# Semaphore thresholds of the layer-norm pass between the two layers rebased on initial leads, so that one count serves all these waits of a chunk

A Trainium2 kernel in raw Bass, reviewed for correctness before it was run.

## The reference

~~~python
import numpy as np
import jax
import jax.numpy as jnp
def _softmax(x, axis=-1):
    return jax.nn.softmax(x, axis=axis)
def _gelu(x):
    return jax.nn.gelu(x, approximate=True)
def _silu(x):
    return jax.nn.silu(x)
def _sigmoid(x):
    return jax.nn.sigmoid(x)
def _layernorm(x, axis=-1, eps=1e-05):
    m = jnp.mean(x, axis=axis, keepdims=True)
    v = jnp.var(x, axis=axis, keepdims=True)
    return (x - m) / jnp.sqrt(v + eps)
def _scatter_add(tgt, idx, src, axis=0):
    return tgt.at[idx].add(src)
def _segment_sum(src, seg, n):
    return jax.ops.segment_sum(src, seg, n)
kernel_name = 'mk_gnn_resnorm_d2_gnn_r8_ebab64'
def setup_inputs(seed: int=0):
    np.random.seed(seed)
    _w = jnp.asarray
    def _rec_inputs():
        import jax
        import jax.numpy as jnp
        _gk = jax.random.key(seed)
        x = -0.0001006 + 1 * jax.random.normal(jax.random.fold_in(_gk, 1), (12500, 96), jnp.float32)
        src = jax.random.randint(jax.random.fold_in(_gk, 2), (200000,), 0, 12500, jnp.int32)
        dst = jax.random.randint(jax.random.fold_in(_gk, 3), (200000,), 0, 12500, jnp.int32)
        _o = jnp.argsort(dst, stable=True)
        src = src[_o]
        dst = dst[_o]
        edge_attr_17 = jax.random.uniform(jax.random.fold_in(_gk, 11), (200000, 17), jnp.float32, 0.0, 1)
        edge_attr_32 = 0.000196303 + 1.00016 * jax.random.normal(jax.random.fold_in(_gk, 12), (200000, 32), jnp.float32)
        return (x, src, dst, edge_attr_17, edge_attr_32)
    x, src, dst, edge_attr_17, edge_attr_32 = _rec_inputs()
    def _L0_gnn_setup():
        import jax, jax.numpy as jnp
        import numpy as np
        N_NODES = 6250
        N_EDGES = 100000
        IN_DIM = 96
        OUT_DIM = 96
        EDGE_DIM = 32
        BN_EPS = 1e-05
        key = jax.random.key(seed)
        ks = jax.random.split(key, 12)
        x = jax.random.normal(ks[0], (N_NODES, IN_DIM), dtype=jnp.float32)
        edge_index = jax.random.randint(ks[1], (2, N_EDGES), 0, N_NODES, dtype=jnp.int64)
        edge_attr = jax.random.normal(ks[2], (N_EDGES, EDGE_DIM), dtype=jnp.float32)
        We = jax.random.normal(ks[3], (EDGE_DIM, IN_DIM), dtype=jnp.float32) / np.sqrt(EDGE_DIM)
        be = jnp.zeros((IN_DIM,), dtype=jnp.float32)
        W1 = jax.random.normal(ks[4], (IN_DIM, OUT_DIM), dtype=jnp.float32) / np.sqrt(IN_DIM)
        b1 = jnp.zeros((OUT_DIM,), dtype=jnp.float32)
        W2 = jax.random.normal(ks[5], (OUT_DIM, OUT_DIM), dtype=jnp.float32) / np.sqrt(OUT_DIM)
        b2 = jnp.zeros((OUT_DIM,), dtype=jnp.float32)
        gamma = jnp.ones((OUT_DIM,), dtype=jnp.float32)
        beta = jnp.zeros((OUT_DIM,), dtype=jnp.float32)
        return {'x': x, 'edge_index': edge_index, 'edge_attr': edge_attr, 'We': We, 'be': be, 'W1': W1, 'b1': b1, 'W2': W2, 'b2': b2, 'gamma': gamma, 'beta': beta}
    _L0_gnn_all = _L0_gnn_setup()
    _L0_gnn_in = {k: v for k, v in _L0_gnn_all.items() if k in ('We', 'be', 'W1', 'b1', 'W2', 'b2', 'gamma', 'beta')}
    del _L0_gnn_all
    def _L1_gnn_setup():
        import jax, jax.numpy as jnp
        import numpy as np
        N = 6250
        E = 100000
        D = 96
        ED = 17
        key = jax.random.key(seed)
        ks = jax.random.split(key, 12)
        x = jax.random.normal(ks[0], (N, D), dtype=jnp.float32)
        edge_index = jax.random.randint(ks[1], (2, E), 0, N, dtype=jnp.int64)
        edge_attr = jax.random.uniform(ks[2], (E, ED), dtype=jnp.float32)
        s = 1.0 / np.sqrt(ED)
        W1 = jax.random.uniform(ks[3], (D, ED), jnp.float32, -s, s)
        b1 = jax.random.uniform(ks[4], (D,), jnp.float32, -s, s)
        s = 1.0 / np.sqrt(D)
        W2 = jax.random.uniform(ks[5], (D, D), jnp.float32, -s, s)
        b2 = jax.random.uniform(ks[6], (D,), jnp.float32, -s, s)
        Ws = jax.random.uniform(ks[7], (D, D), jnp.float32, -s, s)
        bs = jax.random.uniform(ks[8], (D,), jnp.float32, -s, s)
        Wn = jax.random.uniform(ks[9], (D, D), jnp.float32, -s, s)
        bn = jax.random.uniform(ks[10], (D,), jnp.float32, -s, s)
        return {'x': x, 'edge_index': edge_index, 'edge_attr': edge_attr, 'W1': W1, 'b1': b1, 'W2': W2, 'b2': b2, 'Ws': Ws, 'bs': bs, 'Wn': Wn, 'bn': bn}
    _L1_gnn_all = _L1_gnn_setup()
    _L1_gnn_in = {k: v for k, v in _L1_gnn_all.items() if k in ('W1', 'b1', 'W2', 'b2', 'Ws', 'bs', 'Wn', 'bn')}
    del _L1_gnn_all
    return {'x': x, 'src': src, 'dst': dst, 'edge_attr_17': edge_attr_17, 'edge_attr_32': edge_attr_32, 'L0_gnn_We': _L0_gnn_in['We'], 'L0_gnn_be': _L0_gnn_in['be'], 'L0_gnn_W1': _L0_gnn_in['W1'], 'L0_gnn_b1': _L0_gnn_in['b1'], 'L0_gnn_W2': _L0_gnn_in['W2'], 'L0_gnn_b2': _L0_gnn_in['b2'], 'L0_gnn_gamma': _L0_gnn_in['gamma'], 'L0_gnn_beta': _L0_gnn_in['beta'], 'L1_gnn_W1': _L1_gnn_in['W1'], 'L1_gnn_b1': _L1_gnn_in['b1'], 'L1_gnn_W2': _L1_gnn_in['W2'], 'L1_gnn_b2': _L1_gnn_in['b2'], 'L1_gnn_Ws': _L1_gnn_in['Ws'], 'L1_gnn_bs': _L1_gnn_in['bs'], 'L1_gnn_Wn': _L1_gnn_in['Wn'], 'L1_gnn_bn': _L1_gnn_in['bn']}
def reference(x, src, dst, edge_attr_17, edge_attr_32, L0_gnn_We, L0_gnn_be, L0_gnn_W1, L0_gnn_b1, L0_gnn_W2, L0_gnn_b2, L0_gnn_gamma, L0_gnn_beta, L1_gnn_W1, L1_gnn_b1, L1_gnn_W2, L1_gnn_b2, L1_gnn_Ws, L1_gnn_bs, L1_gnn_Wn, L1_gnn_bn):
    import jax
    import jax.numpy as jnp
    def _L0_gnn_ref(x, edge_index, edge_attr, We, be, W1, b1, W2, b2, gamma, beta):
        import jax, jax.numpy as jnp
        import numpy as np
        N_NODES = 6250
        N_EDGES = 100000
        IN_DIM = 96
        OUT_DIM = 96
        EDGE_DIM = 32
        BN_EPS = 1e-05
        src = edge_index[0]
        dst = edge_index[1]
        msg = jax.nn.relu(x[src] + edge_attr @ We + be)
        aggr = jax.ops.segment_sum(msg, dst, num_segments=x.shape[0])
        h = x + aggr
        h = jax.nn.relu(h @ W1 + b1) @ W2 + b2
        mean = jnp.mean(h, axis=0)
        var = jnp.mean(jnp.square(h - mean), axis=0)
        h = (h - mean) * jax.lax.rsqrt(var + BN_EPS) * gamma + beta
        return jax.nn.relu(h)
    def _L1_gnn_ref(x, edge_index, edge_attr, W1, b1, W2, b2, Ws, bs, Wn, bn):
        import jax, jax.numpy as jnp
        import numpy as np
        N = 6250
        E = 100000
        D = 96
        ED = 17
        src, dst = (edge_index[0], edge_index[1])
        h = jax.nn.relu(edge_attr @ W1.T + b1)
        w = h @ W2.T + b2
        msg = w * x[src]
        agg = jax.ops.segment_sum(msg, dst, num_segments=x.shape[0])
        return jax.nn.relu(x @ Ws.T + bs + agg @ Wn.T + bn)
    edge_index = jnp.stack([src, dst])
    x = _layernorm(x + _L0_gnn_ref(x, edge_index, edge_attr_32, L0_gnn_We, L0_gnn_be, L0_gnn_W1, L0_gnn_b1, L0_gnn_W2, L0_gnn_b2, L0_gnn_gamma, L0_gnn_beta), axis=-1)
    x = _layernorm(x + _L1_gnn_ref(x, edge_index, edge_attr_17, L1_gnn_W1, L1_gnn_b1, L1_gnn_W2, L1_gnn_b2, L1_gnn_Ws, L1_gnn_bs, L1_gnn_Wn, L1_gnn_bn), axis=-1)
    return x
_drawn_inputs = setup_inputs
def setup_inputs(seed=0):
    import zlib
    import numpy as np
    out = dict(_drawn_inputs(seed))
    spreads = {'L0_gnn_be': (0.0, 0.1),
     'L0_gnn_b1': (0.0, 0.8),
     'L0_gnn_b2': (0.0, 0.8),
     'L0_gnn_gamma': (1.0, 0.2),
     'L0_gnn_beta': (0.0, 0.1)}
    factors = {}
    for name, (base, spread) in spreads.items():
        noise = np.random.default_rng([zlib.crc32(name.encode()), seed]).standard_normal(out[name].shape)
        drawn = base * np.exp(spread * noise) if base else spread * noise
        out[name] = jnp.asarray(drawn.astype(out[name].dtype))
    for name, factor in factors.items():
        out[name] = (out[name] * factor).astype(out[name].dtype)
    return out
~~~

## The kernel before

This version passed the check below.

Parts that the change does not touch are left out, as marked.

~~~python
import concourse.bass as bass
from concourse import mybir
from contextlib import ExitStack
def gnn_two_layers_kernel(
    nc: bass.Bass,
    x: bass.AP,
    src: bass.AP,
    dst: bass.AP,
    edge_attr_17: bass.AP,
    edge_attr_32: bass.AP,
    We: bass.AP,
    be: bass.AP,
    W1: bass.AP,
    b1: bass.AP,
    W2: bass.AP,
    b2: bass.AP,
    gamma: bass.AP,
    beta: bass.AP,
    V1T: bass.AP,
    c1: bass.AP,
    V2T: bass.AP,
    c2: bass.AP,
# ... lines 23 to 27 left out
):
# ... lines 29 to 32 left out
    ALU = mybir.AluOpType
    ACT = mybir.ActivationFunctionType
    AX = mybir.AxisListType
    ds = bass.ds
    P = 128
    N, D = x.shape
    E, F0 = edge_attr_32.shape
    F1 = edge_attr_17.shape[1]
    TILES = 8
    HALF = TILES // 2
    BLOCK = P * TILES
    BLOCKS = -(-E // BLOCK)
    RING = 4
    ROUNDS = BLOCKS // RING
    assert ROUNDS * RING == BLOCKS
    WINDOW = 96
    META = 12
    SHARED = (BLOCKS * BLOCK - E) // TILES
    EPS = 1e-5
    KN = 4
    PN = 125
    CHUNK = KN * PN
    CHUNKS = N // CHUNK
    CHUNK_ROUNDS = CHUNKS // RING
    assert CHUNKS * CHUNK == N and CHUNKS == CHUNK_ROUNDS * RING + 1
    SPLIT = 112
    BLK_A = P
    BLK_B = BLOCKS - BLK_A
    ea_rows = [edge_attr_32.rearrange("(r j) f -> r (j f)", j=TILES),
               edge_attr_17.rearrange("(r j) f -> r (j f)", j=TILES)]
    EA_LAST = E // TILES - P
    x1 = nc.dram_tensor("x1_rows", (N, D), f32).ap()
    ctx = ExitStack()
    with ctx:
        def sb(name, shape, dt=f32):
            return ctx.enter_context(nc.sbuf_tensor(name, shape, dt))
        def sem(name):
            return ctx.enter_context(nc.semaphore(name))
# ... lines 71 to 137 left out
        bank = [ctx.enter_context(nc.psum_tensor(f"bank{n}", [P, 512], f32)) for n in range(8)]
# ... lines 139 to 198 left out
        z_ready = sem("z_ready")
        row_made = sem("row_made")
        y_ready = sem("y_ready")
        lnst_ready = sem("lnst_ready")
        lnmv_ready = sem("lnmv_ready")
        lnsd_ready = sem("lnsd_ready")
        lnrs_ready = sem("lnrs_ready")
        lnnb_ready = sem("lnnb_ready")
        yn_ready = sem("yn_ready")
        stored = [sem(f"stored{n}") for n in range(RING)]
        WEIGHT_DMAS = 3 * HALF + 4 + 2 + 7
        STORES = [32 * len(range(n, CHUNKS, RING)) for n in range(RING)]
        IDX_GROUPS = [(n, j0) for n in range(4) for j0 in (0, HALF)]
        SHIFTS = [1 << n for n in range((ROUNDS - 1).bit_length())]
        PASSED_SET = 2 * len(SHIFTS) + 2
        META_DUE = 2 * RING
        def each_chunk(eng, body):
# ... lines 216 to 220 left out
            body(CHUNKS - 1, 0)
        def chunk_reuse(eng, semaphore, c, slots=2):
            if not (isinstance(c, int) and c < slots):
                eng.wait_ge(semaphore, c - (slots - 1))
# ... lines 225 to 243 left out
                return self.eng.snap(self.table[-1], min_val=0, max_val=CHUNKS)
            def next_chunk(self):
                return self.eng.snap(self.chunk, min_val=0, max_val=CHUNKS)
            def due_chunk(self):
                return self.eng.snap(self.chunk, min_val=0, max_val=CHUNKS - 1)
            def chunk_done(self):
                self.eng.reg_add(self.chunk, self.chunk, 1)
            def next_far(self):
                self.eng.reg_add(self.far, self.far, 1)
                return self.eng.snap(self.far, min_val=1)
        def chunk_cols(c):
            return ds(c * CHUNK, CHUNK)
        block = ctx.enter_context(nc.Block())
        @block.sync
        def _(sp):
            def rows_of(table):
                return table.rearrange("(q k) f -> q (k f)", k=KN)
            def load_chunk(tile, table, c, semaphore):
                rows = rows_of(table)
                sp.dma_start(tile[0:SPLIT, :], rows[ds(c * PN, SPLIT), :]).then_inc(semaphore, 16)
                sp.dma_start(tile[SPLIT:PN, :], rows[ds(c * PN + SPLIT, PN - SPLIT), :]).then_inc(semaphore, 16)
            def store_chunk(table, c, tile, semaphore):
                rows = rows_of(table)
                sp.dma_start(rows[ds(c * PN, SPLIT), :], tile[0:SPLIT, :]).then_inc(semaphore, 16)
                sp.dma_start(rows[ds(c * PN + SPLIT, PN - SPLIT), :], tile[SPLIT:PN, :]).then_inc(semaphore, 16)
            sp.dma_start(idx[:, :, :], src[0:RING * BLOCK].rearrange("(u p j) -> p u j", p=P, j=TILES)).then_inc(first_idx_in, 16)
            full = (BLOCKS - 1 - BLK_A) // 16 * 16
            for n, (a, tA, tB) in enumerate([(src, raw[0], raw[1]), (dst, raw[2], raw[3])]):
                v = a[0:(BLOCKS - 1) * BLOCK].rearrange("(b e) -> b e", e=BLOCK)
                sp.dma_start(tA, v[0:BLK_A, :]).then_inc(idx_rows_in[2 * n], 16)
                sp.dma_start(tB[0:full, :], v[BLK_A:BLK_A + full, :]).then_inc(idx_rows_in[2 * n + 1], 16)
                sp.dma_start(tB[full:BLK_B - 1, :], v[BLK_A + full:BLOCKS - 1, :]).then_inc(idx_rows_in[2 * n + 1], 16)
                sp.dma_start(tB[BLK_B - 1:BLK_B, :],
                             a[E - BLOCK:E].rearrange("(b e) -> b e", e=BLOCK)).then_inc(idx_rows_in[2 * n + 1], 16)
            sp.wait_ge(pads_set, 2)
            for k in range(HALF):
                sp.dma_start(We_diag[k * F0:(k + 1) * F0, k * D:(k + 1) * D], We[:, :]).then_inc(weights_in, 16)
                sp.dma_start(be_left[:, 0, k * D:(k + 1) * D],
                             be.rearrange("(o d) -> o d", o=1).to_broadcast([3, D])).then_inc(weights_in, 16)
                sp.dma_start(V1_pad[k * F1:(k + 1) * F1, k, :], V1T[:, :]).then_inc(weights_in, 16)
            for tile, w in ((W1_s, W1), (W2_s, W2), (Ws_s, WsT), (Wn_s, WnT)):
                sp.dma_start(tile[:, :], w[:, :]).then_inc(weights_in, 16)
            sp.dma_start(V2_s[0:D, :], V2T[:, :]).then_inc(weights_in, 16)
            sp.dma_start(V2_s[D:D + 1, :], c2.rearrange("(o d) -> o d", o=1)).then_inc(weights_in, 16)
            for tile, w in ((b1_c, b1), (b2_c, b2), (gamma_c, gamma), (beta_c, beta), (c1_c, c1), (bs_c, bs), (bn_c, bn)):
                sp.dma_start(tile, w.rearrange("(d o) -> d o", o=1)).then_inc(weights_in, 16)
            rounds = Rounds(sp, "sp", 1)
            stores = sp.alloc_register("sp_stores")
            loaded = sp.alloc_register("sp_loaded")
            def edges(layer, F, table):
                rounds.start_layer()
                sp.reg_mov(stores, 0)
                def load_edges(start, u, s):
                    sp.wait_ge(eaT_made, s + 1)
                    sp.dma_start(ea[:, u, 0:TILES * F], ea_rows[layer][ds(start, P), :]).then_inc(ea_in[u], 16)
                def stored_so_far():
                    return sp.snap(stores, min_val=0, max_val=CHUNKS - 1)
                def store(c):
                    sp.wait_ge(ck_yn_ready, c + 1)
                    store_chunk(out, c, ck_yn, ck_stored)
                    sp.wait_ge(ck_stored, c * 32 + 32)
                    sp.sem_inc(ck_yn_free, 1)
                    sp.reg_add(stores, stores, 1)
                def load(c):
                    sp.wait_ge(ck_out_ready, c + (layer * CHUNKS + 1))
                    load_chunk(ck_rows, table, c, ck_rows_in)
                def one_round(t):
                    for u in range(RING):
                        last = isinstance(t, int) and t == ROUNDS - 1 and u == RING - 1
                        load_edges(EA_LAST if last else t * (RING * P) + u * P, u, t * RING + (u + layer * BLOCKS))
                    if layer == 0 and isinstance(t, int) and t == 0:
                        sp.wait_ge(meta_set, 3)
                    rounds.load(t, META_DUE)
                    sp.reg_mov(loaded, rounds.chunk)
                    with sp.If(rounds.due() >= rounds.next_chunk() + 1):
                        load(rounds.due_chunk())
                        rounds.chunk_done()
                    if layer:
                        store_if_behind()
                def store_if_behind():
                    with sp.If(sp.snap(loaded, min_val=0, max_val=CHUNKS) >= sp.snap(stores, min_val=0, max_val=CHUNKS) + 1):
                        store(stored_so_far())
                one_round(0)
                with sp.Fori(1, ROUNDS - 1) as t:
                    one_round(t)
                one_round(ROUNDS - 1)
                if layer:
                    sp.reg_mov(loaded, rounds.chunk)
                    store_if_behind()
                with sp.If(rounds.next_chunk() < CHUNKS):
                    with sp.Fori(rounds.next_chunk(), CHUNKS) as c:
                        load(c)
                        if layer:
                            store(c)
            edges(0, F0, x)
            def load(c, u):
                chunk_reuse(sp, y_ready, c, RING)
                load_chunk(xr[:, u, :], x, c, xr_in[u])
            def store(c, u):
                sp.wait_ge(yn_ready, c + 1)
                store_chunk(x1, c, yn[:, u, :], stored[u])
            AHEAD = 2 * RING - 1
            for c in range(AHEAD):
                load(c, c % RING)
            with sp.Fori(0, CHUNK_ROUNDS - 2) as t:
                for u in range(RING):
                    load(t * RING + (u + AHEAD), (u + AHEAD) % RING)
                    store(t * RING + u, u)
            for c in range((CHUNK_ROUNDS - 2) * RING, CHUNKS):
                if c + AHEAD < CHUNKS:
                    load(c + AHEAD, (c + AHEAD) % RING)
                store(c, c % RING)
            for n in range(RING):
                sp.wait_ge(stored[n], STORES[n])
            edges(1, F1, x1)
            sp.wait_ge(ck_stored, 32 * CHUNKS)
        @block.gpsimd
        def _(pool):
            nc.gpsimd.memset(ident[:, :], 0.0).then_inc(consts_set, 1)
            pool.wait_ge(consts_set, 1)
            nc.gpsimd.affine_select(out=ident[:, :], in_=ident[:, :], compare_op=ALU.not_equal, fill=1.0,
                                    base=0, pattern=[[-1, P]], channel_multiplier=1).then_inc(consts_set, 1)
            nc.gpsimd.memset(We_diag[:, :], 0.0).then_inc(pads_set, 1)
            nc.gpsimd.memset(V1_pad[:, :, :], 0.0).then_inc(pads_set, 1)
            nc.gpsimd.iota(iota_row[:, :], pattern=[[1, WINDOW]], base=0, channel_multiplier=0,
                           allow_small_or_imprecise_dtypes=True).then_inc(consts_set, 1)
            nc.gpsimd.memset(ones[:, :], 1.0).then_inc(consts_set, 1)
            nc.gpsimd.memset(pick3[:, :], 0.0).then_inc(consts_set, 1)
            nc.gpsimd.memset(be_rows[:, :], 0.0).then_inc(consts_set, 1)
            nc.gpsimd.iota(chunk_end[:, :], pattern=[[0, 1]], base=CHUNK, channel_multiplier=CHUNK,
                           allow_small_or_imprecise_dtypes=True).then_inc(consts_set, 1)
            pool.wait_ge(consts_set, 7)
            nc.gpsimd.memset(pick3[0:3, :], 1.0).then_inc(consts_set, 1)
            pool.wait_ge(consts_set, 8)
            nc.gpsimd.memset(hT[D:D + 1, :], 1.0).then_inc(consts_set, 1)
            pool.wait_ge(consts_set, 9)
            nc.gpsimd.memset(eps_c[:, :], EPS).then_inc(consts_set, 1)
            def gather(layer, table):
                with pool.Fori(0, ROUNDS) as t:
                    for u in range(RING):
                        s = t * RING + (u + layer * BLOCKS)
                        pool.wait_ge(idx_ready, s + 1)
                        pool.wait_ge(agg_made, s + 1)
                        pool.sem_inc(pool_waited, 1)
                        for j in range(TILES):
                            nc.gpsimd.indirect_dma_start(
                                out=g[:, u, j * D:(j + 1) * D], out_offset=None, in_=table[:, :],
                                in_offset=bass.IndirectOffsetOnAxis(ap=idx[:, u, j:j + 1].bitcast(u32), axis=0),
                            ).then_inc(rows_in[u][j // HALF], 16)
            def normalize(c, u):
                pool.wait_ge(lnnb_ready, c + 1)
                if lag(c, RING):
                    pool.wait_ge(stored[u], uses_before(c, u))
                pool.sem_inc(pool_waited, 1)
                for k in range(KN):
                    last = nc.gpsimd.tensor_scalar(yn[:, u, k * D:(k + 1) * D], y[:, u, k * D:(k + 1) * D],
                                                   lnrs[:, u, k:k + 1], lnnb[:, u, k:k + 1], ALU.mult, ALU.add)
                last.then_inc(yn_ready, 1)
            pool.wait_ge(first_idx_in, 16)
            pool.sem_inc(idx_ready, RING)
            gather(0, x)
            each_chunk(pool, normalize)
            for n in range(RING):
                pool.wait_ge(stored[n], STORES[n])
            gather(1, x1)
        @block.tensor
        def _(pe):
            for q in (eaT_made, eaT_ready, h_made, hT_ready, feat_made, joined, msg_ready, rel_set,
                      onehot_ready, agg_made, agg_added):
                pe.sem_inc(q, RING)
            for q in (ck_mid_made, ck_mid_ready, ck_out_made, ck_out_ready, ck_yn_free):
                pe.sem_inc(q, 1)
            pe.wait_ge(consts_set, 2)
            for q, (n, j0) in enumerate(IDX_GROUPS):
                nb = BLK_B if n % 2 else BLK_A
                pe.wait_ge(rows_cast, n + 1)
                if q >= 6:
                    pe.wait_ge(idx_taken, q - 5)
                for k in range(HALF):
                    last = nc.tensor.transpose(bank[2 + q % 6][:, k * P:k * P + nb],
                                               rowsf[0:nb, n, :].rearrange("b (p j) -> b j p", j=TILES)[:, j0 + k, :],
                                               ident[0:nb, 0:nb])
                last.then_inc(idx_turned, 1)
            pe.wait_ge(diag_set, 4)
            pe.wait_ge(consts_set, 10)
            pe.wait_ge(idx_taken, 3)
            for t in range(2):
                nc.tensor.matmul(bank[4][:, t * P * 2:t * P * 2 + BLK_A], ones[:, :], diag[:, 2 * t, :], start=True, stop=True)
                last = nc.tensor.matmul(bank[4][:, t * P * 2 + BLK_A:t * P * 2 + BLOCKS], ones[0:BLK_B, :],
                                        diag[0:BLK_B, 2 * t + 1, 0:BLK_B], start=True, stop=True)
            last.then_inc(idx_turned, 1)
            pe.wait_ge(least_set, PASSED_SET)
            nc.tensor.matmul(bank[1][:, 0:ROUNDS], ones[0:CHUNKS, :], passed[:, :], start=True, stop=True).then_inc(idx_turned, 1)
            pe.wait_ge(weights_in, 16 * WEIGHT_DMAS)
            pe.wait_ge(be_split, 9)
            pe.wait_ge(idx_taken, 9)
            pe.wait_ge(meta_set, 3)
            rounds = Rounds(pe, "pe", META_DUE + 1)
            def turn_edges(u, s, uses, F):
                pe.wait_ge(ea_in[u], uses * 16 + 16)
                pe.wait_ge(eaT_ready, s + RING)
                rows = HALF * F
                for h in range(2):
                    last = nc.tensor.transpose(ps_eaT[0:rows, h * P:(h + 1) * P],
                                               ea[:, u, h * rows:(h + 1) * rows], ident[:, :])
                last.then_inc(eaT_made, 1)
            def features0(b, u, s):
                pe.wait_ge(eaT_ready, s + (RING + 1))
                for h in range(2):
                    pe.wait_ge(joined, s * 2 + (RING + h - 1))
                    nc.tensor.matmul(ps_feat[h][:, 0:HALF * D], pick3[:, :], be_rows[:, :], start=True, stop=False)
                    nc.tensor.matmul(ps_feat[h][:, 0:HALF * D], eaT[:, u % 2, h * P:(h + 1) * P], We_diag[:, :],
                                     start=False, stop=True).then_inc(feat_made, 1)
            def features1(b, u, s):
                pe.wait_ge(eaT_ready, s + (RING + 1))
                for h in range(2):
                    pe.wait_ge(hT_ready, b * 2 + (RING + h - 1))
                    for k in range(HALF):
                        last = nc.tensor.matmul(ps_h[h][0:D, k * P:(k + 1) * P], V1_pad[:, k, :],
                                                eaT[0:HALF * F1, u % 2, h * P:(h + 1) * P], start=True, stop=True)
                    last.then_inc(h_made, 1)
                for h in range(2):
                    pe.wait_ge(hT_ready, b * 2 + (RING + h + 1))
                    pe.wait_ge(joined, s * 2 + (RING + h - 1))
                    for k in range(HALF):
                        j = h * HALF + k
                        last = nc.tensor.matmul(ps_feat[h][:, k * D:(k + 1) * D], hT[:, j * P:(j + 1) * P], V2_s[:, :],
                                                start=True, stop=True)
                    last.then_inc(feat_made, 1)
            def aggregate(u, s, lo, hi, messages_ready):
                def window(of):
                    for j in range(TILES):
                        if j % HALF == 0:
                            messages_ready(s, j // HALF)
                        last = nc.tensor.matmul(ps_agg[0:D, 0:WINDOW], g[:, u, j * D:(j + 1) * D], of[:, j, :],
                                                start=(j == 0), stop=(j == TILES - 1))
                    return last
                with pe.If(hi >= lo + WINDOW):
                    with pe.Fori(lo + WINDOW, hi + 1, WINDOW) as w:
                        pe.wait_ge(far_onehot, rounds.next_far())
                        window(onehot_far).then_inc(far_made, 1)
                    pe.wait_ge(far_added, pe.snap(rounds.far, min_val=1))
                pe.wait_ge(onehot_ready, s + (RING + 1))
                pe.wait_ge(agg_added, s + RING)
                window(onehot).then_inc(agg_made, 1)
            def chunk_turn(layer, n):
                pe.wait_ge(ck_rows_in, n * 32 + 32)
                pe.wait_ge(ck_out_ready, n + 1)
                for k in range(KN):
                    last = nc.tensor.transpose(ps_ck[0:D, k * PN:(k + 1) * PN], ck_rows[:, k * D:(k + 1) * D],
                                               ident[0:PN, 0:PN])
                last.then_inc(ck_turned, 1)
            def chunk_first_product(layer, c, n):
                pe.wait_ge(ck_in_ready, n + 1)
                pe.wait_ge(ck_mid_ready, n + 1)
                to = ps_ck_mid[0:D, 0:CHUNK]
                if layer == 0:
                    nc.tensor.matmul(to, W1_s[:, :], ck_in[:, :], start=True, stop=True).then_inc(ck_mid_made, 1)
                else:
                    nc.tensor.matmul(to, Wn_s[:, :], aggB[:, chunk_cols(c)], start=True, stop=False)
                    nc.tensor.matmul(to, Ws_s[:, :], ck_in[:, :], start=False, stop=True).then_inc(ck_mid_made, 1)
            def chunk_last(layer, n):
                pe.wait_ge(ck_mid_ready, n + 2)
                if layer == 0:
                    nc.tensor.matmul(ps_ck[0:D, 0:CHUNK], W2_s[:, :], ck_mid[:, :], start=True, stop=True).then_inc(ck_out_made, 1)
                else:
                    for k in range(KN):
                        last = nc.tensor.transpose(ps_ck[0:PN, k * D:(k + 1) * D], ck_mid[:, k * PN:(k + 1) * PN],
                                                   ident[0:D, 0:D])
                    last.then_inc(ck_out_made, 1)
            def edges(layer, F, features, messages_ready):
                rounds.start_layer()
# ... lines 516 to 550 left out
            def turn_back(c, u):
                v = u % 2
                pe.wait_ge(z_ready, c + 1)
                chunk_reuse(pe, y_ready, c)
                for k in range(KN):
                    last = nc.tensor.transpose(ps_row[v][0:PN, k * D:(k + 1) * D], z[:, v, k * PN:(k + 1) * PN],
                                               ident[0:D, 0:D])
                last.then_inc(row_made, 1)
            each_chunk(pe, turn_back)
            edges(1, F1, features1, lambda s, h: pe.wait_ge(joined, s * 2 + (RING + h + 1)))
        @block.scalar
        def _(act):
# ... lines 563 to 622 left out
            def normalize_roots(c, u):
                act.wait_ge(lnmv_ready, c + 1)
                nc.scalar.activation(lnsd[:, u, :], lnmv[:, u, :, 1], ACT.Sqrt, bias=eps_c[0:PN, :]).then_inc(lnsd_ready, 1)
            act.wait_ge(bn_step, 1)
            nc.scalar.activation(bn_tmp[:, 0:1], bnmv[:, 1:2], ACT.Sqrt, bias=eps_c[0:D, :]).then_inc(bn_step, 1)
            act.wait_ge(bn_step, 6)
            def batch_norm(c, u):
                v = u % 2
                chunk_reuse(act, row_made, c)
                nc.scalar.activation(permuted(z[:, v, :]), by_node(aggA[:, chunk_cols(c)]),
                                     ACT.Relu, bias=shift_bn[:, :], scale=scale_bn[:, :]).then_inc(z_ready, 1)
# ... lines 634 to 640 left out
        def _(dve):
# ... lines 642 to 719 left out
                                        ps_ck[0:D, 0:CHUNK].rearrange("d (k p) -> d k p", k=KN),
                                        aggA[:, chunk_cols(c)].rearrange("d (p k) -> d k p", k=KN),
                                        ALU.add).then_inc(ck_in_ready, 1)
            def result0(c, n):
                chunk = aggA[:, chunk_cols(c)]
                dve.wait_ge(ck_out_made, n + 2)
                nc.vector.tensor_scalar(chunk, ps_ck[0:D, 0:CHUNK], b2_c, None, ALU.add).then_inc(ck_out_ready, 1)
                dve.wait_ge(ck_out_ready, n + 2)
                nc.vector.bn_stats(bnst[:, ds(c * 6, 6)], chunk).then_inc(stats_ready, 1)
            def result1(c, n):
                dve.wait_ge(ck_out_made, n + 2)
                nc.vector.tensor_tensor(ck_y[:, :], ps_ck[0:PN, 0:KN * D], ck_rows[:, :], ALU.add).then_inc(ck_out_ready, 1)
                dve.wait_ge(ck_out_ready, n + 2)
                for k in range(KN):
                    last = nc.vector.bn_stats(ck_lnst[:, 6 * k:6 * k + 6], ck_y[:, k * D:(k + 1) * D])
                last.then_inc(ck_lnst_ready, 1)
                dve.wait_ge(ck_lnst_ready, c + 1)
                dve.sem_inc(dve_waited, 1)
                for k in range(KN):
                    last = nc.vector.bn_aggr(ck_lnmv[:, k, :], ck_lnst[:, 6 * k:6 * k + 6])
                last.then_inc(ck_lnmv_ready, 1)
            def normalized1(c, n):
                dve.wait_ge(ck_lnsd_ready, c + 1)
                nc.vector.reciprocal(ck_lnrs[:, :], ck_lnsd[:, :]).then_inc(ck_lnrs_ready, 1)
                dve.wait_ge(ck_lnrs_ready, c + 1)
                nc.vector.scalar_tensor_tensor(out=ck_lnnb[:, :], in0=ck_lnmv[:, :, 0], scalar=-1.0, in1=ck_lnrs[:, :],
                                               op0=ALU.mult, op1=ALU.mult).then_inc(ck_lnnb_ready, 1)
                dve.wait_ge(ck_lnnb_ready, c + 1)
                dve.wait_ge(ck_yn_free, c + 1)
                for k in range(KN):
                    last = nc.vector.tensor_scalar(ck_yn[:, k * D:(k + 1) * D], ck_y[:, k * D:(k + 1) * D],
                                                   ck_lnrs[:, k:k + 1], ck_lnnb[:, k:k + 1], ALU.mult, ALU.add)
                last.then_inc(ck_yn_ready, 1)
            def edges(layer, op, early, late):
                agg = (aggA, aggB)[layer]
                rounds.start_layer()
                def build_onehot(to, of):
                    for j in range(TILES):
                        last = nc.vector.tensor_scalar(to[:, j, :], iota_row[:, :], of[:, j:j + 1], None, ALU.is_equal)
                    return last
                def add_window(start):
                    return nc.vector.tensor_tensor(agg[:, ds(start, WINDOW)], ps_agg[0:D, 0:WINDOW],
                                                   agg[:, ds(start, WINDOW)], ALU.add)
                with dve.Fori(0, ROUNDS) as t:
                    rounds.load(t)
                    for u in range(RING):
                        b = t * RING + u
                        s = t * RING + (u + layer * BLOCKS)
                        lo, hi = rounds.reach(u)
                        nc.vector.tensor_copy(rel[:, :], rel_all[:, ds(b * TILES, TILES)]).then_inc(rel_set, 1)
                        nc.vector.tensor_copy(rel_far[:, :], rel_all[:, ds(b * TILES, TILES)]).then_inc(rel_set, 1)
                        dve.wait_ge(rel_set, s * 2 + (RING + 2))
                        build_onehot(onehot, rel).then_inc(onehot_ready, 1)
                        if u in early:
                            with dve.If(rounds.due() >= rounds.next_chunk() + 1):
                                c = rounds.due_chunk()
                                early[u](c, c + layer * CHUNKS)
                        for h in range(2):
                            half = g[:, u, h * HALF * D:(h + 1) * HALF * D]
                            dve.wait_ge(feat_made, s * 2 + (RING + h + 1))
                            dve.wait_ge(rows_in[u][h], t * (16 * HALF) + (layer * ROUNDS + 1) * (16 * HALF))
                            nc.vector.tensor_tensor(half, ps_feat[h][:, 0:HALF * D], half, op).then_inc(joined, 1)
                        nc.vector.tensor_copy(idx[:, u, :], src_all[:, ds((b + RING) * TILES, TILES)]).then_inc(idx_ready, 1)
                        with dve.If(hi >= lo + WINDOW):
                            with dve.Fori(lo + WINDOW, hi + 1, WINDOW) as w:
                                f = rounds.next_far()
                                nc.vector.tensor_scalar(rel_far[:, :], rel_far[:, :], -float(WINDOW), None,
                                                        ALU.add).then_inc(far_rel_set, 1)
                                dve.wait_ge(far_rel_set, f)
                                build_onehot(onehot_far, rel_far).then_inc(far_onehot, 1)
                                dve.wait_ge(far_made, f)
                                add_window(w).then_inc(far_added, 1)
                                dve.wait_ge(far_added, f)
                        dve.wait_ge(agg_made, s + (RING + 1))
                        add_window(lo).then_inc(agg_added, 1)
                        dve.wait_ge(agg_added, s + (RING + 1))
                        if u in late or u == RING - 1:
                            with dve.If(rounds.due() >= rounds.next_chunk() + 1):
                                if u in late:
                                    c = rounds.due_chunk()
                                    late[u](c, c + layer * CHUNKS)
                                if u == RING - 1:
                                    rounds.chunk_done()
                with dve.If(rounds.next_chunk() < CHUNKS):
                    with dve.Fori(rounds.next_chunk(), CHUNKS) as c:
                        for stage in (*early.values(), *late.values()):
                            stage(c, c + layer * CHUNKS)
            edges(0, ALU.add, {1: input0, 3: result0}, {})
            dve.wait_ge(stats_ready, CHUNKS)
            nc.vector.bn_aggr(bnmv[:, :], bnst[:, :]).then_inc(bn_step, 1)
            dve.wait_ge(bn_step, 2)
            nc.vector.reciprocal(bn_tmp[:, 1:2], bn_tmp[:, 0:1]).then_inc(bn_step, 1)
            dve.wait_ge(bn_step, 3)
            nc.vector.tensor_tensor(scale_bn[:, :], bn_tmp[:, 1:2], gamma_c, ALU.mult).then_inc(bn_step, 1)
            dve.wait_ge(bn_step, 4)
            nc.vector.scalar_tensor_tensor(out=shift_bn[:, :], in0=bnmv[:, 0:1], scalar=-1.0, in1=scale_bn[:, :],
                                           op0=ALU.mult, op1=ALU.mult).then_inc(bn_step, 1)
            dve.wait_ge(bn_step, 5)
            nc.vector.tensor_tensor(shift_bn[:, :], shift_bn[:, :], beta_c, ALU.add).then_inc(bn_step, 1)
            def add_input(c, u):
                dve.wait_ge(row_made, c + 1)
                dve.wait_ge(xr_in[u], uses_before(c, u) + 32)
                chunk_reuse(dve, yn_ready, c, RING)
                nc.vector.tensor_tensor(y[:, u, :], ps_row[u % 2][0:PN, 0:KN * D], xr[:, u, :], ALU.add).then_inc(y_ready, 1)
            def stats(c, u):
                dve.wait_ge(y_ready, c + 1)
                for k in range(KN):
                    last = nc.vector.bn_stats(lnst[:, u, 6 * k:6 * k + 6], y[:, u, k * D:(k + 1) * D])
                last.then_inc(lnst_ready, 1)
            def mean_and_variance(c, u):
                dve.wait_ge(lnst_ready, c + 1)
                dve.sem_inc(dve_waited, 1)
                for k in range(KN):
                    last = nc.vector.bn_aggr(lnmv[:, u, k, :], lnst[:, u, 6 * k:6 * k + 6])
                last.then_inc(lnmv_ready, 1)
            def inverse(c, u):
                dve.wait_ge(lnsd_ready, c + 1)
                nc.vector.reciprocal(lnrs[:, u, :], lnsd[:, u, :]).then_inc(lnrs_ready, 1)
            def offset(c, u):
                dve.wait_ge(lnrs_ready, c + 1)
                nc.vector.scalar_tensor_tensor(out=lnnb[:, u, :], in0=lnmv[:, u, :, 0], scalar=-1.0, in1=lnrs[:, u, :],
                                               op0=ALU.mult, op1=ALU.mult).then_inc(lnnb_ready, 1)
            def norm_chunk(c, u):
                if lag(c, 2):
                    inverse(c - 2, (u - 2) % RING)
                add_input(c, u)
                if lag(c, 2):
                    offset(c - 2, (u - 2) % RING)
                if lag(c, 1):
                    mean_and_variance(c - 1, (u - 1) % RING)
                stats(c, u)
            each_chunk(dve, norm_chunk)
            mean_and_variance(CHUNKS - 1, (CHUNKS - 1) % RING)
            for c in (CHUNKS - 2, CHUNKS - 1):
                inverse(c, c % RING)
                offset(c, c % RING)
            edges(1, ALU.mult, {3: result1}, {3: normalized1})
_INS = ['x', 'src', 'dst', 'edge_attr_17', 'edge_attr_32', 'L0_gnn_We', 'L0_gnn_be', 'L0_gnn_W1', 'L0_gnn_b1',
        'L0_gnn_W2', 'L0_gnn_b2', 'L0_gnn_gamma', 'L0_gnn_beta', 'L1_gnn_W1', 'L1_gnn_b1', 'L1_gnn_W2', 'L1_gnn_b2',
        'L1_gnn_Ws', 'L1_gnn_bs', 'L1_gnn_Wn', 'L1_gnn_bn']
_TRANSPOSED = ('L1_gnn_W1', 'L1_gnn_W2', 'L1_gnn_Ws', 'L1_gnn_Wn')
_OUTS = [((12500, 96), 'float32')]
def kernel(**inputs):
    import numpy as _np
    import concourse.bacc as _bacc
    from concourse import mybir as _mybir
    from concourse.bass_utils import run_bass_kernel_spmd as _run
    nc = _bacc.Bacc("TRN2", target_bir_lowering=False, num_devices=1)
    arrays, args = {}, []
    for name in _INS:
        a = _np.asarray(inputs[name])
        a = _np.ascontiguousarray(a.T if name in _TRANSPOSED else a)
        arrays[f"in_{name}_dram"] = a
        args.append(nc.dram_tensor(f"in_{name}_dram", a.shape, _mybir.dt.from_np(a.dtype), kind="ExternalInput").ap())
    for i, (shape, dtype) in enumerate(_OUTS):
        dt = _mybir.dt.from_np(_np.dtype(dtype))
        args.append(nc.dram_tensor(f"out_{i}_dram", shape, dt, kind="ExternalOutput").ap())
    gnn_two_layers_kernel(nc, *args)
    r = _run(nc, [arrays], core_ids=[0])
    got = tuple(r.results[0][f"out_{i}_dram"] for i in range(len(_OUTS)))
    return got[0]
~~~

## The change

The pass between the two GNN layers runs 25 chunks through a software pipeline in which the Vector engine works on chunks c, c-1 and c-2 in one trip. The change gives `lnst_ready`, `lnsd_ready`, `lnrs_ready` and `yn_ready` a head start equal to their pipeline lag (1, 2, 2 and `RING`), added once by the tensor engine at kernel start. All those waits in a trip can then compare with the same value `n = c + 1`, so the Vector sequencer computes one register value per chunk for them instead of several. The special case for the first uses of the `y` slots also goes away, and the store on the sync queue and the drain after the loop are shifted to match.

~~~diff
--- before.py
+++ after.py
@@ -339,9 +339,9 @@
             def load(c, u):
                 chunk_reuse(sp, y_ready, c, RING)
                 load_chunk(xr[:, u, :], x, c, xr_in[u])
             def store(c, u):
-                sp.wait_ge(yn_ready, c + 1)
+                sp.wait_ge(yn_ready, c + (RING + 1))
                 store_chunk(x1, c, yn[:, u, :], stored[u])
             AHEAD = 2 * RING - 1
             for c in range(AHEAD):
                 load(c, c % RING)
@@ -412,8 +412,10 @@
                       onehot_ready, agg_made, agg_added):
                 pe.sem_inc(q, RING)
             for q in (ck_mid_made, ck_mid_ready, ck_out_made, ck_out_ready, ck_yn_free):
                 pe.sem_inc(q, 1)
+            for q, lead in ((lnst_ready, 1), (lnsd_ready, 2), (lnrs_ready, 2), (yn_ready, RING)):
+                pe.sem_inc(q, lead)
             pe.wait_ge(consts_set, 2)
             for q, (n, j0) in enumerate(IDX_GROUPS):
                 nb = BLK_B if n % 2 else BLK_A
                 pe.wait_ge(rows_cast, n + 1)
@@ -815,45 +817,46 @@
             nc.vector.scalar_tensor_tensor(out=shift_bn[:, :], in0=bnmv[:, 0:1], scalar=-1.0, in1=scale_bn[:, :],
                                            op0=ALU.mult, op1=ALU.mult).then_inc(bn_step, 1)
             dve.wait_ge(bn_step, 5)
             nc.vector.tensor_tensor(shift_bn[:, :], shift_bn[:, :], beta_c, ALU.add).then_inc(bn_step, 1)
-            def add_input(c, u):
-                dve.wait_ge(row_made, c + 1)
+            def add_input(n, c, u):
                 dve.wait_ge(xr_in[u], uses_before(c, u) + 32)
-                chunk_reuse(dve, yn_ready, c, RING)
+                dve.wait_ge(row_made, n)
+                dve.wait_ge(yn_ready, n)
                 nc.vector.tensor_tensor(y[:, u, :], ps_row[u % 2][0:PN, 0:KN * D], xr[:, u, :], ALU.add).then_inc(y_ready, 1)
-            def stats(c, u):
-                dve.wait_ge(y_ready, c + 1)
+            def stats(n, u):
+                dve.wait_ge(y_ready, n)
                 for k in range(KN):
                     last = nc.vector.bn_stats(lnst[:, u, 6 * k:6 * k + 6], y[:, u, k * D:(k + 1) * D])
                 last.then_inc(lnst_ready, 1)
-            def mean_and_variance(c, u):
-                dve.wait_ge(lnst_ready, c + 1)
+            def mean_and_variance(n, u):
+                dve.wait_ge(lnst_ready, n)
                 dve.sem_inc(dve_waited, 1)
                 for k in range(KN):
                     last = nc.vector.bn_aggr(lnmv[:, u, k, :], lnst[:, u, 6 * k:6 * k + 6])
                 last.then_inc(lnmv_ready, 1)
-            def inverse(c, u):
-                dve.wait_ge(lnsd_ready, c + 1)
+            def inverse(n, u):
+                dve.wait_ge(lnsd_ready, n)
                 nc.vector.reciprocal(lnrs[:, u, :], lnsd[:, u, :]).then_inc(lnrs_ready, 1)
-            def offset(c, u):
-                dve.wait_ge(lnrs_ready, c + 1)
+            def offset(n, u):
+                dve.wait_ge(lnrs_ready, n)
                 nc.vector.scalar_tensor_tensor(out=lnnb[:, u, :], in0=lnmv[:, u, :, 0], scalar=-1.0, in1=lnrs[:, u, :],
                                                op0=ALU.mult, op1=ALU.mult).then_inc(lnnb_ready, 1)
             def norm_chunk(c, u):
+                n = c + 1
                 if lag(c, 2):
-                    inverse(c - 2, (u - 2) % RING)
-                add_input(c, u)
+                    inverse(n, (u - 2) % RING)
+                add_input(n, c, u)
                 if lag(c, 2):
-                    offset(c - 2, (u - 2) % RING)
+                    offset(n, (u - 2) % RING)
                 if lag(c, 1):
-                    mean_and_variance(c - 1, (u - 1) % RING)
-                stats(c, u)
+                    mean_and_variance(n, (u - 1) % RING)
+                stats(n, u)
             each_chunk(dve, norm_chunk)
-            mean_and_variance(CHUNKS - 1, (CHUNKS - 1) % RING)
+            mean_and_variance(CHUNKS + 1, (CHUNKS - 1) % RING)
             for c in (CHUNKS - 2, CHUNKS - 1):
-                inverse(c, c % RING)
-                offset(c, c % RING)
+                inverse(c + 3, c % RING)
+                offset(c + 3, c % RING)
             edges(1, ALU.mult, {3: result1}, {3: normalized1})
 _INS = ['x', 'src', 'dst', 'edge_attr_17', 'edge_attr_32', 'L0_gnn_We', 'L0_gnn_be', 'L0_gnn_W1', 'L0_gnn_b1',
         'L0_gnn_W2', 'L0_gnn_b2', 'L0_gnn_gamma', 'L0_gnn_beta', 'L1_gnn_W1', 'L1_gnn_b1', 'L1_gnn_W2', 'L1_gnn_b2',
         'L1_gnn_Ws', 'L1_gnn_bs', 'L1_gnn_Wn', 'L1_gnn_bn']
~~~

## The check

The check is the build for the chip, then a run in the instruction-level simulator with its race detector on. The run must end, and the outputs must be finite and agree with the reference within bounds. The ways it can end:

A. it passes
B. a data race: two accesses to the same memory (SBUF, PSUM or DRAM) that nothing orders, a PSUM bank conflict among them
C. a semaphore race: a wait that different increments can meet, or an increment or clear that is not ordered with a wait and can change what the wait sees
D. deadlock or hang: instructions wait on each other for ever, whether the build finds the cycle, the simulator stops, or the run times out
E. NaN or inf turns up in an output or on the way
F. wrong values: finite, but they differ from the reference by more than the check allows
G. a read of memory that was never written or still holds another tile's data, or an access out of bounds
H. the build refuses the kernel: no space, an operand or instruction that the hardware rules do not allow, or a check of the builder such as low-precision accumulation
I. the chip stops the program with an error

## The review, before the run

The geometry is N = 12500, `CHUNK` = 500, `CHUNKS` = 25, `RING` = 4 and `CHUNK_ROUNDS` = 6. The change alters only semaphore values and waits. Operands, tiles, banks and arithmetic stay as they were.

**`yn_ready` (lead 4).** Pool adds one per chunk, and SP and DVE wait.
- The slot `y[:, u, :]` may be overwritten at chunk c once Pool has normalized chunk c-4. That is c-3 real increments, and the old wait was `c - (slots - 1)` = c-3. With the lead it is c+1 = `n`, which matches `dve.wait_ge(yn_ready, n)`.
- For c = 0..3 the waits 1..4 are met by the lead alone, so the pipeline starts. At c = 4 the wait is 5, which is the lead plus Pool's first chunk.
- SP's store of chunk c needs c+1 real increments, hence `c + (RING + 1)`. At c = 0 this is 5. At c = 24 it is 29, the final total 25 + 4.

**`lnst_ready` (lead 1).** At trip c, `mean_and_variance` handles chunk c-1 after c calls of `stats`, so the value is c+1 = `n`. The trip at c = 1 waits for 2 = 1 + 1. The tail `mean_and_variance(CHUNKS + 1, ...)` waits for 26 = 25 + 1. The lead cannot let it through early, because every wait still needs the newest `bn_stats` group. This matters because the Trainium skill ("VectorE: DVE Perf Modes") says that queue order alone does not make a same-engine read-after-write safe.

**`lnsd_ready` (lead 2).** `inverse` at trip c handles chunk c-2 and needs c-1 ACT increments, so c+1 = `n`. At c = 2 that is 3 = 2 + 1. ACT cannot run ahead, since `normalize_roots` for chunk c-1 needs the `lnmv_ready` that DVE posts later in the same trip. The tail `inverse(c + 3, ...)` gives 26 and 27 for c = 23 and 24, against totals of 2 + 24 and 2 + 25.

**`lnrs_ready` (lead 2).** `offset` follows `inverse` of the same chunk, after c-1 reciprocals. The value is c+1 = `n`, and the tail values are again 26 and 27.

**Semaphores without a lead.** `row_made` and `y_ready` are compared with `n` = c+1, as before. `lnmv_ready` and `lnnb_ready` keep `c + 1` in `normalize_roots` and `normalize`. PE's and SP's reuse waits use `y_ready`, which has no lead.

**Mixed incrementers.** Each rebased semaphore now has PE as a second source.
- The lead is PE's first work, before `pe.wait_ge(consts_set, 2)`. The real increments follow `turn_back`'s `row_made`, so they come causally after the lead. No set without the lead can meet a wait.
- The passing version already has this shape. `ck_yn_free` gets its lead from PE, increments from SP and a wait on DVE. `rel_set` and `agg_added` get a PE lead, then DVE increments and DVE waits.

**Deadlock.** Moving `xr_in` ahead of `row_made` only permutes waits that must all hold before the add. `xr` loads run 7 chunks ahead and depend on `y_ready` of earlier chunks. The thresholds are equivalent, so no new cycle arises.

**Buffers in flight.** `lnst`, `lnmv`, `lnrs` and `lnnb` have their slots picked by the same `u` expressions. The edges that protected reuse are the same edges, with both sides shifted.

**Builder.** Three waits in a row before the add already occurred with constants in the peeled last chunk (c = 24). `n` is an ordinary `c + 1` expression, already used before. `sem_inc` with 4 on PE also exists already.

**Least trust.** The parts left out deserve the least trust. A hidden wait on one of the four semaphores would now be loose by its lead. The visible producers and consumers form a complete chain: DVE stats, DVE aggregate, ACT root, DVE inverse and offset, Pool normalize, SP store. Layer 1 uses separate `ck_` semaphores, so a hidden consumer is unlikely.

Chances: A 94%, B 2%, C 2%, D 1%, E 0%, F 0.5%, G 0%, H 0.5%, I 0%.

Forecast: A

## The result

The version passed the check.

## Which parts matter

Each of these was run through the same check:

- the change without its part at lines 343 to 343 (from `sp.wait_ge(yn_ready, c + 1)`) of the kernel before: failed with a data race ("RaceCondition: Single-core race (core 0) / READ(shared_f) without proper synchronization with prior op WRITE(shared_f) which is Pool instruction #1586, but this READ is only synchronized with Pool instructions through #17. The current op is SDMA packets on HWDGE queue of SP (qSPDynamicHW) engines 0,1,2,3,4,5,6,7,8,9,10,11,12,13,14,15 (#296 on engine 0). / Prior Instruction I-1005 :  PL TensorScalarPtr out=[dt.float32@shared_f_set+1536:[[4096, 125], [1, 96]]] in=[dt.float32@shared_f_set:[[4096, 125], [1, 96]], dt.float32@lnrs_set:[[16, 125], [1, 1]], dt.f")
- the change without its part at lines 835 to 839 (from `def inverse(c, u):`) of the kernel before: deadlocked ("DeadlockException: Deadlock detected! / simulate(): machine quiescent with 7 timeline(s) still parked — deadlock: /   core 0 I-1004: parked on SemWait { wait: SyncWait { sync_type: semaphore, id: 176, ant_name: Some("lnnb_ready"), wait_mode: sem_ge_imm, wait_value: Some(1), wait_reg: None }, receive_overhead_ns: 8 }")

## Why

The change keeps every ordering edge and, on four semaphores, shifts both of its ends by the same amount. PE adds a lead to four semaphores, `((lnst_ready, 1), (lnsd_ready, 2), (lnrs_ready, 2), (yn_ready, RING))`, and each wait on them rises by that lead. In chunk c, `n = c + 1` then serves waits that concern different chunks.

**`yn_ready`, the store side.** Pool's `last.then_inc(yn_ready, 1)` orders the normalized rows before SP's store.
- Chunk c needs c + 1 real increments. With the lead of 4 that is `sp.wait_ge(yn_ready, c + (RING + 1))`: 5 for chunk 0, and 29 = 25 + 4 for chunk 24.
- The run that kept `c + 1` decides this place. Chunk 0 would wait for 1, which the lead alone meets, so the store may read `yn` before Pool has written it.
- That run failed with a data race: an SP-queue DMA read against a Pool `TensorScalarPtr` write, "only synchronized with Pool instructions through #17".

**`yn_ready`, the reuse side.** DVE overwrites `y[:, u, :]` after `dve.wait_ge(yn_ready, n)`.
- Chunk 4 waits for 5, which is the lead plus Pool's first chunk, the last user of that slot.
- Chunks 0 to 3 pass on the lead, as `chunk_reuse` let them pass before.

**`lnsd_ready`.** In trip c, `inverse(n, (u - 2) % RING)` reads chunk c-2.
- That chunk needs c - 1 real increments, plus 2, which is `n`. At c = 2 the wait is 3 = 2 + 1.
- The run that kept the old bodies of `inverse` and `offset` received `n` and waited for `n + 1`. At c = 2 that is 4, the lead plus two roots.
- In DVE's code order `inverse` stands at the head of the trip and `mean_and_variance(n, (u - 1) % RING)` near its end. ACT's second root waits for `lnmv_ready` at 2, and that `mean_and_variance` posts it. DVE therefore waits for ACT, and ACT waits for a DVE instruction that stands behind the waiting one.
- The simulator reported a deadlock and printed one parked wait: `lnnb_ready` at 1, still unmet. This fits, because the first `offset` also stands behind that `inverse`. The parked DVE and ACT waits are deduced from the code, not printed.

**`lnrs_ready` and `lnst_ready`.** `offset` follows c - 1 reciprocals, so c - 1 + 2 = `n`. `mean_and_variance` follows c calls of `stats`, so c + 1 = `n`. Both are same-engine dependencies, and both waits still need the newest increment. A lead larger by one would let the reader start one increment early (not run).

**The tail.** `mean_and_variance(CHUNKS + 1, ...)` waits for 26 = 25 + 1. `inverse(c + 3, ...)` and its `offset` wait for 26 and 27, and each total reaches 27. An argument one higher at the end would never be met (not run).

**Two incrementers.** Each wait needs the lead and the full real count together, so a late lead can only delay a waiter. The passing run shows that the race detector accepts this form.

The evidence has two limits. No run leaves out the line of leads, the `add_input` or `stats` changes, or the tail arguments one by one. Nothing shown says whether the change saves time.

## On a chip

The Trainium skill, "VectorE: DVE Perf Modes", reports a trn2 bug in which dense completion increments of semaphores from one engine can deadlock another; nothing shown says whether the simulator models it, and the change adds only one increment to each of four semaphores at the start. The speed that one shared count is meant to bring rests on nothing shown and needs a run on a chip.

## The review in hindsight

The forecast was right. The deciding step was to work out each threshold as lead plus real increments at the first trip, at the first slot reuse and in the tail, for instance "At c = 0 this is 5. At c = 24 it is 29, the final total 25 + 4."

The sentence "ACT cannot run ahead, since `normalize_roots` for chunk c-1 needs the `lnmv_ready` that DVE posts later in the same trip" names the order that the deadlocked run turns into a cycle. The review used it only to rule out a false early pass. It could also have said that the same order leaves `lnsd_ready` no room for a threshold one higher.

One statement is loose: "`xr` loads run 7 chunks ahead". They run 7 ahead of the stores. `chunk_reuse(sp, y_ready, c, RING)` holds load 7 until `y_ready` is 4, so they run at most 4 ahead of the adds. The conclusion does not depend on it.

## What to carry to other kernels

When a semaphore gets an initial lead, list every wait on it on every engine and raise each by the lead: one wait left behind can let a reader through before the real increments it needs, which is the fault of the store's wait in the run that raced. When a function's parameter changes from a chunk number to a threshold, change callers and bodies together, since one extra count made a pipelined engine wait for work that stands behind the wait in its own code. Check the first trip, the first reuse of a slot and the last wait against the final total.
